# A change to a kernel

A Trainium2 kernel in raw Bass. Each change is traced through the code before it is run; then its result is given, and at the end why.

## The inputs

From the reference program:

~~~python
kernel_name = 'mk_seq_preln_d2_jaxref_r4_7ef2dd'
~~~

The reference program's inputs, by name, type and shape:

~~~text
L0_attn_x: float32 [16, 512, 256]
L0_attn_w_lhs: float32 [1, 1, 256]
L0_attn_w_rhs: float32 [1, 1, 256]
L0_ffn_kernel: bfloat16 [256, 256]
L0_ffn_input_scale: float32 [1]
L0_ffn_kernel_scale: float32 [1]
L0_ffn_bias: bfloat16 [256]
L1_attn_norm_w: float32 [256]
L1_attn_norm_b: float32 [256]
L1_attn_in_proj_w: float32 [1024, 256]
L1_attn_in_proj_b: float32 [1024]
L1_attn_conv_w: float32 [512, 1, 4]
L1_attn_conv_b: float32 [512]
L1_attn_x_proj_w: float32 [32, 512]
L1_attn_x_proj_b: float32 [32]
L1_attn_dt_proj_w: float32 [512, 512]
L1_attn_dt_proj_b: float32 [512]
L1_attn_A_log: float32 [512, 16]
L1_attn_D_param: float32 [512]
L1_attn_out_proj_w: float32 [256, 512]
L1_attn_out_proj_b: float32 [256]
L1_ffn_gate_w: float32 [8, 256]
L1_ffn_experts_gate_up: float32 [8, 704, 256]
L1_ffn_experts_down: float32 [8, 256, 352]
L1_ffn_shared_gate_w: float32 [704, 256]
L1_ffn_shared_up_w: float32 [704, 256]
L1_ffn_shared_down_w: float32 [256, 704]
L1_ffn_shared_expert_gate_w: float32 [1, 256]
~~~

## The kernel

This version passes the check below. Parts that the changes do not touch are left out, as marked.

~~~python
import concourse.bass as bass
from concourse import mybir
from contextlib import ExitStack
NB, T, D = 16, 512, 256
P = 128
TT = T // P
DC = D // P
DI = 512
MC = DI // P
NS = 16
TAPS = 4
E, I, SI = 8, 352, 704
# ... lines 13 to 16 left out
UNITS = NS * MC
# ... lines 18 to 24 left out
class Banks:
    def __init__(self, tensors, full):
        self.tensors, self.full = tensors, full
        self.fills, self.last = [0] * len(full), [None] * len(full)
        self.uses = {}
    def add(self, name, bank, *readers):
        self.uses[name] = (bank, self.fills[bank], self.last[bank], readers)
        self.fills[bank] += 1
        self.last[bank] = name
    def may_fill(self, eng, name, b, done, before):
        bank, _, last, _ = self.uses[name]
        if last:
            for sem, i in self.uses[last][3]:
                done(eng, sem, b, i)
        else:
            for sem, _ in self.uses[self.last[bank]][3]:
                before(eng, sem, b)
# ... lines 42 to 48 left out
def build(nc, a, out):
    x3_d = nc.dram_tensor("x3_scratch", (NB * T, D), fp32, kind="Internal").ap()
    x4_d = nc.dram_tensor("x4_scratch", (NB * T, D), fp32, kind="Internal").ap()
    base_d = nc.dram_tensor("base_scratch", (NB * T, D), fp32, kind="Internal").ap()
    bd = nc.dram_tensor("b_scratch", (NB * NS, T), fp32, kind="Internal").ap()
    xs_d = nc.dram_tensor("slots_in", (SLOTS_T * P, D), fp32, kind="Internal").ap()
    ys_d = nc.dram_tensor("slots_out", (SLOTS_T * P, D), fp32, kind="Internal").ap()
    top = ExitStack()
    with top:
# ... lines 58 to 60 left out
        def sem(name):
            taken.append(nc.alloc_semaphore(name=name))
            return taken[-1]
        ident = psb("ident", [P, P])
# ... lines 65 to 68 left out
        place = psb("weights", [P, DC * 2 * SI + len(SC) * D])
        w_su = place[:, 0:DC * 2 * SI].rearrange("p (c n) -> p c n", c=DC)
        w_sd = place[:, DC * 2 * SI:].rearrange("p (c n) -> p c n", c=len(SC))
        banks = [top.enter_context(nc.psum_tensor(f"bank{k}", [P, 512], fp32)) for k in range(8)]
        layers(nc, sem, a, ident, identb, oh, topw, sharew, place, w_su, w_sd, banks, x3_d, x4_d, bd, xs_d)
        nc.clear_and_free_semaphores(taken)
        nc.all_engine_barrier()
        experts(nc, sem, a, out, ident, oh, topw, sharew, w_su, w_sd, banks, x3_d, x4_d, base_d, xs_d, ys_d)
def layers(nc, sem, a, ident, identb, oh, topw, sharew, place, w_su, w_sd, banks, x3_d, x4_d, bd, xs_d):
    ctx = ExitStack()
    with ctx:
        def sb(name, shape, dt=fp32):
            return ctx.enter_context(nc.sbuf_tensor(name, shape, dt))
        w_in = place[:, 0:DC * 2 * DI].rearrange("p (c n) -> p c n", c=DC)
        w_dt = place[:, DC * 2 * DI:DC * 2 * DI + MC * DI].rearrange("p (c n) -> p c n", c=MC)
        w_x = sb("w_x", [P, MC, 2 * NS])
        w_out = sb("w_out", [P, MC, D])
        w_gate = sb("w_gate", [P, DC, E + 1])
        kern = sb("kern", [P, DC, D], bf16)
        kq = sb("kq", [P, DC, D], bf16)
        wl, wr = sb("wl", [P, DC]), sb("wr", [P, DC])
        s_in, s_k = sb("s_in", [P, 1]), sb("s_k", [P, 1])
        rs_in, rs_k, s_both = sb("rs_in", [P, 1]), sb("rs_k", [P, 1]), sb("s_both", [P, 1])
        fbias = sb("fbias", [P, D], bf16)
        nw, nb_ = sb("nw", [P, DC]), sb("nb_", [P, DC])
        in_b, in_bh = sb("in_b", [P, 2 * MC]), sb("in_bh", [P, 2 * MC])
        cw, cb = sb("cw", [P, MC, TAPS]), sb("cb", [P, MC])
# ... lines 96 to 101 stand in the diff
        iota8 = sb("iota8", [P, E])
        nought = sb("nought", [P, TT])
        x = sb("x", [P, TT, D])
        xn = sb("xn", [P, TT, D])
        st123, st5 = sb("st123", [P, TT, 6]), sb("st5", [P, TT, 6])
        mv = sb("mv", [P, 4, TT, 2])
        ve = sb("ve", [P, 4, TT])
        rstd, shift = sb("rstd", [P, 4, TT]), sb("shift", [P, 4, TT])
        r34 = sb("r34", [P, TT])
        xl, xr = sb("xl", [P, DC, T]), sb("xr", [P, DC, T])
        nmax, rsum, rinv = sb("nmax", [P, TT]), sb("rsum", [P, TT]), sb("rinv", [P, TT])
        prob = sb("prob", [P, TT, T])
        xc = sb("xc", [P, MC, TAPS - 1 + T])
        probT = xc[:, :, TAPS - 1:]
        x1 = sb("x1", [P, TT, D])
        r4T = sb("r4T", [P, DC, T])
        xb, yb = (r4T[:, k, :].bitcast(bf16).rearrange("p (t d) -> p t d", t=TT) for k in range(2))
        pf = prob[:, :, :].rearrange("p t n -> p (t n)")
        qs, qm = (pf[:, k * TT * D:(k + 1) * TT * D].rearrange("p (t d) -> p t d", t=TT) for k in range(2))
        qb = xb
        qT = sb("qT", [P, DC, T], bf16)
        x2 = sb("x2", [P, TT, D])
        res = sb("res", [P, TT, D])
        base3 = sb("base3", [P, 2, TT, D])
        r4 = xn
        zs, zt = sb("zs", [P, 2, MC, T]), prob
        cs = sb("cs", [P, MC, T])
        ch, ct = cs[:, 0:2, :], cs[:, 2:4, :]
        sp = cs
        u = sb("u", [P, 2, MC, T])
        delta, du = sb("delta", [P, 2, MC, T]), sb("du", [P, MC, T])
        bs = sb("bs", [NS, T])
        cT = sb("cT", [P, 2, TT, NS])
        bbc = sb("bbc", [P, 4, T])
        dbu = sb("dbu", [P, 4, T])
# ... lines 137 to 145 stand in the diff
        m8 = sb("m8", [P, TT, E])
        i8, f8 = sb("i8", [P, TT, E], u32), sb("f8", [P, TT, E])
        ohb = sb("ohb", [P, 2, TT, E])
        sg, sg1, sg2 = sb("sg", [P, TT]), sb("sg1", [P, TT]), sb("sg2", [P, TT])
        sems = {}
        SHARED = {"norm_stats": ["stats1", "stats2", "stats3"], "norm_mv": ["mv1", "mv2", "mv3"],
                  "norm_ve": ["ve1", "ve2", "ve3"], "norm_rstd": ["rstd1", "mean_rstd1", "shift1", "rstd2", "rstd3", "mean_rstd3", "shift3"],
                  "norm5_step": ["ve5", "rstd5", "mean_rstd5", "shift5"],
                  "inner_step": ["sq4", "mul4", "ve4", "rstd4"],
                  "q_step": ["q_scaled", "q_expo", "q_magic", "q_added", "q_rounded", "q_nan"],
                  "router_step": ["lg_ready", "lmax_ready", "lsub_ready", "lsum_ready", "lrec_ready", "score_ready", "max_ready",
                                  "idx_ready", "idxf_ready", "oh_ready", "sg1_ready", "sg2_ready"]}
        PLACE = {step: (group, i) for group, steps in SHARED.items() for i, step in enumerate(steps)}
        def S(name):
            name = PLACE.get(name, (name,))[0]
            if name not in sems:
                sems[name] = sem(name)
            return sems[name]
        PER = dict(x_loaded=1, stats5=1, mv5=1, xn_ready=1, xl_ready=DC, xr_ready=DC, neg_max=TT, prob_ready=TT,
                   inv_ready=1, probT_ready=TT, x1_ready=2, xb_ready=1, q_ready=1, qT_ready=1, yb_ready=2, yb2_ready=1,
                   x2_ready=1, res_ready=1, base_a=1, base_ready=1, r4_ready=1, r4T_ready=DC, xc_ready=MC, zh_ready=MC,
# ... lines 167 to 173 stand in the diff
                "x3_stored": 16, "x4_stored": 16}
        def done(eng, name, b, i=None):
            name, i = PLACE.get(name, (name, i))
            n, k = PER[name], UNIT.get(name, 1)
            i = n - 1 if i is None else i
            eng.wait_ge(S(name), b * (n * k) + k * (2 + i))
        def before(eng, name, b, i=0):
            name = PLACE.get(name, (name,))[0]
            n, k = PER[name], UNIT.get(name, 1)
            if isinstance(b, int) and b == 0:
                i = max(i, 0)
            eng.wait_ge(S(name), b * (n * k) + k * (1 + i))
        attn = Banks(banks[2:3], [sem("attn_full")])
        proj = Banks(banks[0:2], [sem(f"proj_full{k}") for k in range(2)])
        late = Banks(banks[3:4], [sem("late_full")])
        scan = Banks(banks[4:6], [sem(f"scan_full{k}") for k in range(2)])
        order = [(f"xT{c}", ("xr_ready", c)) for c in range(DC)]
        order += [(f"score{i}", ("neg_max", i), ("prob_ready", i)) for i in range(TT)]
        order += [(f"probT{t}", ("probT_ready", t)) for t in range(TT)] + [(f"av{k}", ("x1_ready", k)) for k in range(2)]
        order += [("qT", ("qT_ready", 0))] + [(f"ffn{k}", ("yb_ready", k)) for k in range(2)]
        for name, *readers in order:
            attn.add(name, 0, *readers)
        order = [(f"r4T{c}", ("r4T_ready", c)) for c in range(DC)] + [(f"in{MC + m}", ("zt_ready", m)) for m in range(MC)]
        order += [(f"in{m}", ("xc_ready", m)) for m in range(MC)] + [("xB", ("bs_ready", 0))]
        order += [(f"dt{m}", ("dt_raw", m)) for m in range(MC)] + [("xC", ("cT_ready", 0))]
# ... lines 199 to 205 stand in the diff
                            [(f"x4T{c}", ("x4T_ready", c)) for c in range(DC)] + [("logit", ("lg_ready", 0))]:
            late.add(name, 0, reader)
        AT = dict(
            yT=(0, 0, 2, 2), y=(1, 2, 3, 3), out=(3, 6), x3=(7, 11), stats5=12, rstd5=12, x4=13, x4T_pe=(15, 18),
            x4T=(17, 19), logit=23, lg=26, lexp=27, score=29, route=32,
            stats3=0, rstd3=0, res=1, r4=2, r4T_pe=5, r4T=6, in_z=(9, 11, 12, 14), z=(11, 13, 14, 16), zs=(14, 15, 17, 18),
            base=14, in_x=(15, 17, 19, 21), xc=(17, 19, 21, 23), tap=(18, 20, 24, 26), conv=(19, 21, 25, 27), tanh=(20, 22, 26, 28),
            u=(22, 24, 28, 30), xB_pe=31, bs=35, dt_pe=(33, 37, 43, 49), raw=(38, 42, 48, 54), cut=(40, 44, 50, 55),
            sp_exp=(41, 45, 51, 56), xC_pe=54, cT=58, sp_ln=56, delta=60,
# ... lines 215 to 221 left out
        def issue(streams, n):
            for stream in streams:
                while stream[1] <= n:
                    stream[1] = next(stream[0], END)
        def turns(eng, scans, attention_of, projections_of, late_of, weights_here=lambda: None):
            issue(spread(attention_of(0, 0)), END - 1)
            weights_here()
            streams = spread(projections_of(0, 0), attention_of(1, 1))
            for n in range(UNITS + 1):
                issue(streams, n)
# ... lines 232 to 236 left out
            with eng.Fori(0, NB // 2 - 2) as i:
                turn(i * 2 + 1, 1)
                turn(i * 2 + 2, 0)
            turn(NB - 3, 1)
            turn(NB - 2, 0, attention=False)
            turn(NB - 1, 1, projections=False, attention=False)
            issue(spread(late_of(NB - 1, 1)), END - 1)
        def db(n):
            return banks[6 + n % 2]
# ... lines 246 to 252 stand in the diff
                 (cb, a["conv_b"]), (xb_b, a["x_bb"]), (xb_c, a["x_bc"].partition_broadcast(P)),
                 (dt_b, a["dt_b"]), (dpar, a["d_param"]), (alog, a["a_log"].rearrange("(m p) s -> p m s", p=P)),
                 (out_b, a["out_b"].partition_broadcast(P)), (kern, a["kernel"].rearrange("(c p) n -> p c n", p=P))]
        large = [(w_in, a["w_in"].rearrange("(c p) n -> p c n", p=P)), (w_dt, a["w_dt"].rearrange("(c p) n -> p c n", p=P)),
                 (w_x, a["w_x"].rearrange("(c p) n -> p c n", p=P)), (w_out, a["w_out"].rearrange("(c p) n -> p c n", p=P)),
                 (w_gate, a["w_gate"].rearrange("(c p) n -> p c n", p=P))]
        def ap(t):
            return t if isinstance(t, bass.AP) else t[tuple(slice(None) for _ in t.shape)]
        def start_at_one(eng, names, bank_sems=()):
# ... lines 262 to 267 left out
        def _(sp_):
            start_at_one(sp_, list(PER), attn.full + proj.full + late.full + scan.full)
            x_v = a["x"].rearrange("b (j p) d -> p (b j) d", p=P)
            x3_v, x4_v = (d.rearrange("(g p) d -> p g d", p=P) for d in (x3_d, x4_d))
            def load(b):
                before(sp_, "x1_ready", b)
# ... lines 274 to 283 left out
            def rows(b, states):
                for s in states:
                    before(sp_, "dbu_ready", b, (s - 3) * MC)
                    sp_.dma_start(bbc[:, s % 4, :], bd[bass.ds(b * NS + s, 1), :].rearrange("a t -> (a t)").partition_broadcast(P))\
                        .then_inc(S(f"b_row{s % 4}"), 16)
            def store(b, par):
                done(sp_, "x3_ready", b)
                sp_.dma_start(x3_v[:, bass.ds(b * TT, TT), :], base3[:, par, :, :]).then_inc(S("x3_stored"), 16)
                done(sp_, "x4_ready", b)
                sp_.dma_start(x4_v[:, bass.ds(b * TT, TT), :], x4[:, :, :]).then_inc(S("x4_stored"), 16)
            def turn(b, par, with_late=True, with_load=True):
# ... lines 295 to 300 left out
                rows(b, range(8, NS))
# ... lines 302 to 316 left out
            sp_.wait_ge(S("x3_stored"), 16 * (NB + 1))
# ... lines 318 to 320 left out
        def _(pool):
# ... lines 322 to 326 left out
            g.memset(ident[:, :], 0.0).then_inc(id_zero, 1)
# ... lines 328 to 330 left out
            for m in (ident, identb):
                g.affine_select(out=m[:, :], in_=m[:, :], compare_op=ALU.not_equal, fill=1.0, base=0,
                                pattern=[[-1, P]], channel_multiplier=1).then_inc(id_ready, 1)
            g.iota(iota8[:, :], pattern=[[1, E]], base=0, channel_multiplier=0,
                   allow_small_or_imprecise_dtypes=True).then_inc(iota_ready, 1)
            def rstd_of(b, n, mvn):
                done(pool, f"mv{n}", b)
                g.tensor_tensor(ve[:, mvn, :], mv[:, mvn, :, 1], eps[:, :], ALU.add).then_inc(S(f"ve{n}"), 1)
# ... lines 339 to 343 left out
                g.tensor_tensor(shift[:, mvn, :], mv[:, mvn, :, 0], rstd[:, mvn, :], ALU.mult).then_inc(S(f"mean_rstd{n}"), 1)
                done(pool, f"mean_rstd{n}", b)
                g.tensor_tensor(shift[:, mvn, :], nought[:, :], shift[:, mvn, :], ALU.subtract).then_inc(S(f"shift{n}"), 1)
            def attention_of(b, par):
# ... lines 348 to 353 left out
                g.tensor_tensor(qb[:, :, :], qm[:, :, :], qs[:, :, :], ALU.add).then_inc(S("q_ready"), 1)
            def projections_of(b, par):
# ... lines 356 to 358 left out
                g.tensor_tensor(r34[:, :], rstd[:, 2, :], rstd[:, 2, :], ALU.mult).then_inc(S("sq4"), 1)
                done(pool, "sq4", b)
                g.tensor_tensor(r34[:, :], r34[:, :], mv[:, 2, :, 1], ALU.mult).then_inc(S("mul4"), 1)
                done(pool, "mul4", b)
                g.tensor_tensor(r34[:, :], r34[:, :], eps[:, :], ALU.add).then_inc(S("ve4"), 1)
# ... lines 364 to 366 left out
                before(pool, "x3_stored", b, -1)
                before(pool, "x4_ready", b, -1)
                done(pool, "x2_ready", b)
                for j in range(TT):
                    last = g.tensor_tensor(base3[:, par, j, :], x2[:, j, :], out_b[:, :], ALU.add)
                last.then_inc(S("base_a"), 1)
                done(pool, "base_a", b)
                done(pool, "res_ready", b)
                done(pool, "r4_ready", b)
                g.tensor_tensor(base3[:, par, :, :], base3[:, par, :, :], res[:, :, :], ALU.add).then_inc(S("base_ready"), 1)
            def late_of(b, par):
# ... lines 378 to 397 stand in the diff
        def _(act):
            f = nc.scalar.activation
            act.wait_ge(a_loaded, 16 * len(small))
            f(amat[:, :, :], alog[:, :, :], ACT.Exp).then_inc(consts, 1)
            def normed(b, n, mvn, src, dst, name):
                done(act, f"shift{n}", b)
                for j in range(TT):
                    last = f(dst[:, j, :], src[:, j, :], ACT.Identity, bias=shift[:, mvn, j:j + 1], scale=rstd[:, mvn, j:j + 1])
                last.then_inc(S(name), 1)
# ... lines 407 to 432 left out
            def projections_of(b, par):
# ... lines 434 to 449 left out
                def z_of(m):
                    proj.filled(act, f"in{MC + m}", b)
                    f(zs[:, par, m, :], proj[f"in{MC + m}"][:, :], ACT.Identity, bias=in_bh[:, MC + m:MC + m + 1], scale=0.5)\
# ... lines 453 to 458 left out
                def tap_of(m):
# ... lines 460 to 462 left out
                    else:
                        before(act, "delta_ready", b)
                    f(ch[:, m % 2, :], xc[:, m, 0:T], ACT.Identity, bias=cbh[:, m:m + 1], scale=cwh[:, m, 0:1])\
# ... lines 466 to 473 left out
                before(act, "b_stored", b)
                f(bs[:, :], proj["xB"][0:NS, :], ACT.Identity, bias=xb_b[:, 0:1]).then_inc(S("bs_ready"), 1)
                done(act, "bs_ready", b)
                act.dma_start(bd[bass.ds(b * NS, NS), :], bs[:, :]).then_inc(S("b_stored"), 16)
                def raw_of(m):
                    proj.filled(act, f"dt{m}", b)
                    f(delta[:, par, m, :], proj[f"dt{m}"][:, :], ACT.Identity, bias=dt_b[:, m:m + 1]).then_inc(S("dt_raw"), 1)
# ... lines 481 to 491 left out
            def late_of(b, par):
                yield AT["x4"]
                before(act, "x4_stored", b)
                normed(b, 5, 3, base3[:, par], x4, "x4_ready")
                for c in range(DC):
                    yield AT["x4T"][c]
                    late.filled(act, f"x4T{c}", b)
                    f(x4T[:, c, :], late[f"x4T{c}"][:, :], ACT.Copy).then_inc(S("x4T_ready"), 1)
# ... lines 500 to 503 left out
            def scans(b, par, streams):
                for n in range(UNITS):
                    s, m = divmod(n, MC)
                    if n < MC:
                        done(act, "delta_ready", b, m)
                    before(act, "scan_done", b, n - 1)
                    f(db(n)[:, :], delta[:, par, m, :], ACT.Exp, scale=amat[:, m, s:s + 1]).then_inc(S("da_ready"), 1)
                    issue(streams, n - 1)
                issue(streams, END - 1)
            turns(act, scans, attention_of, projections_of, late_of)
        @block.vector
        def _(dve):
            v = nc.vector
            dve.wait_ge(a_loaded, 16 * len(small))
            dve.wait_ge(consts, 1)
            v.tensor_scalar(amat[:, :, :], amat[:, :, :], -1.0, None, ALU.mult).then_inc(amat_ready, 1)
            v.tensor_scalar(in_bh[:, :], in_b[:, :], 0.5, None, ALU.mult).then_inc(amat_ready, 1)
            v.tensor_scalar(cwh[:, :, :], cw[:, :, :], 0.5, None, ALU.mult)
            v.tensor_scalar(cbh[:, :], cb[:, :], 0.5, None, ALU.mult)
# ... lines 523 to 528 stand in the diff
                wait(0)
                v.tensor_scalar(m.bitcast(i32), q.bitcast(i32), 0x7F800000, None, ALU.bitwise_and).then_inc(e_sem[1], 1)
                wait(1)
                v.tensor_scalar(m, m, 2.0 ** -6, 1.5 * 2.0 ** 20, ALU.max, ALU.mult).then_inc(e_sem[2], 1)
                wait(2)
                v.tensor_tensor(q, q, m, ALU.add).then_inc(e_sem[3], 1)
                wait(3)
                v.tensor_tensor(m, q, m, ALU.subtract).then_inc(e_sem[4], 1)
                wait(4)
                v.tensor_scalar(q, m, 3.4e38 / 460.0, 0.0, ALU.mult, ALU.mult).then_inc(e_sem[5], 1)
            kq_q, kq_m = qs[:, 0:DC, :], qm[:, 0:DC, :]
            to_e4m3(kern[:, :, :], rs_k[:, 0:1], kq_q, kq_m, lambda n: dve.wait_ge(kq_chain, n + 1), [kq_chain] * 6)
            dve.wait_ge(kq_chain, 6)
            v.tensor_tensor(kq[:, :, :], kq_m, kq_q, ALU.add).then_inc(kq_chain, 1)
            dve.wait_ge(kq_chain, 7)
            dve.wait_ge(zero_ready, 5)
            dve.wait_ge(iota_ready, 1)
            def stats(b, n, mvn, src):
                st = st5 if n == 5 else st123
                if n == 1:
                    before(dve, "mv1", b)
                if n == 5:
                    before(dve, "mv5", b)
# ... lines 552 to 559 left out
            def normed(b, n, mvn, src, dst, name):
                done(dve, f"rstd{n}", b)
                for j in range(TT):
                    last = v.tensor_scalar(dst[:, j, :], src[:, j, :], mv[:, mvn, j, 0:1], rstd[:, mvn, j:j + 1],
                                           ALU.subtract, ALU.mult)
                last.then_inc(S(name), 1)
            def attention_of(b, par):
# ... lines 567 to 573 left out
                for k in range(2):
# ... lines 575 to 580 left out
                    for i in (2 * k, 2 * k + 1):
                        last = v.scalar_tensor_tensor(x1[:, i, :], attn[f"av{k}"][:, (i % 2) * D:(i % 2 + 1) * D], rinv[:, i:i + 1],
                                                      x[:, i, :], ALU.mult, ALU.add)
# ... lines 584 to 595 left out
                for j in range(TT):
                    last = v.tensor_tensor(yb[:, j, :], yb[:, j, :], fbias[:, :], ALU.add)
                last.then_inc(S("yb2_ready"), 1)
                done(dve, "yb2_ready", b)
                v.tensor_tensor(x2[:, :, :], x1[:, :, :], yb[:, :, :], ALU.add).then_inc(S("x2_ready"), 1)
            def projections_of(b, par):
# ... lines 602 to 604 left out
                def conv(m):
                    done(dve, "conv_first", b, m)
                    for k in range(1, TAPS):
                        if k > 1:
                            done(dve, "conv_tap", b, (TAPS - 2) * m + k - 2)
                        v.scalar_tensor_tensor(ch[:, m % 2, :], xc[:, m, k:k + T], cwh[:, m, k:k + 1], ch[:, m % 2, :],
                                               ALU.mult, ALU.add).then_inc(S("conv_tap" if k < TAPS - 1 else "conv_ready"), 1)
                def u_of(m):
                    done(dve, "conv_tanh", b, m)
                    v.scalar_tensor_tensor(u[:, par, m, :], ct[:, m % 2, :], 1.0, ch[:, m % 2, :], ALU.add, ALU.mult).then_inc(S("u_ready"), 1)
                def zs_of(m):
                    done(dve, "zt_ready", b, m)
                    v.scalar_tensor_tensor(zs[:, par, m, :], zt[:, m, :], 1.0, zs[:, par, m, :], ALU.add, ALU.mult).then_inc(S("zs_ready"), 1)
                steps = [(AT["conv"][m], 1, conv, m) for m in range(MC)] + [(AT["u"][m], 0, u_of, m) for m in range(MC)] + \
                        [(AT["zs"][m], 2, zs_of, m) for m in range(MC)]
# ... lines 620 to 622 left out
                def cut(m):
                    done(dve, "dt_raw", b, m)
                    v.tensor_scalar(sp[:, m, :], delta[:, par, m, :], 40.0, None, ALU.min).then_inc(S("dt_min"), 1)
# ... lines 626 to 628 left out
                    step(m)
                yield AT["cT"]
                proj.filled(dve, "xC", b)
                v.tensor_tensor(cT[:, par, :, :], proj["xC"][:, 0:TT * NS].rearrange("p (t s) -> p t s", s=NS),
                                xb_c[:, :].unsqueeze(1).broadcast_to([P, TT, NS]), ALU.add).then_inc(S("cT_ready"), 1)
                yield AT["delta"]
                for m in range(MC):
                    done(dve, "dt_ln", b, m)
                    v.tensor_tensor(delta[:, par, m, :], delta[:, par, m, :], sp[:, m, :], ALU.max).then_inc(S("delta_ready"), 1)
            def late_of(b, par):
# ... lines 639 to 650 stand in the diff
                    if k == 0:
                        done(dve, "base_ready", b)
                    x3 = base3[:, par, 2 * k:2 * k + 2, :]
                    v.tensor_tensor(x3, late[f"out{k}"][:, :].rearrange("p (j d) -> p j d", j=2), x3, ALU.add).then_inc(S("x3_ready"), 1)
                yield AT["stats5"]
                done(dve, "x3_ready", b)
                stats(b, 5, 3, base3[:, par])
                yield AT["lg"]
                late.filled(dve, "logit", b)
# ... lines 660 to 663 left out
                v.tensor_tensor(lsub[:, :, :], lg[:, :, 0:E], lmax[:, :].unsqueeze(2).broadcast_to([P, TT, E]), ALU.subtract)\
# ... lines 665 to 667 left out
                v.tensor_reduce(lsum[:, :], lexp[:, :, :], AX.X, ALU.add).then_inc(S("lsum_ready"), 1)
# ... lines 669 to 671 left out
                v.tensor_tensor(score[:, :, :], lexp[:, :, :], lrec[:, :].unsqueeze(2).broadcast_to([P, TT, E]), ALU.mult)\
# ... lines 673 to 696 left out
                v.tensor_scalar(sg1[:, :], sg[:, :], 1.0, None, ALU.add).then_inc(S("sg1_ready"), 1)
# ... lines 698 to 701 left out
            def scans(b, par, streams):
                def add_state(s, t):
                    scan.filled(dve, f"hT{s}.{t}", b)
                    hT, c = scan[f"hT{s}.{t}"], cT[:, par, t, s:s + 1]
                    if s == 0:
                        v.tensor_scalar(acc[:, t, :], hT[:, :], c, None, ALU.mult).then_inc(S("acc_ready"), 1)
                    else:
                        done(dve, "acc_ready", b, (s - 1) * TT + t)
                        v.scalar_tensor_tensor(acc[:, t, :], hT[:, :], c, acc[:, t, :], ALU.mult, ALU.add).then_inc(S("acc_ready"), 1)
                done(dve, "cT_ready", b)
                for n in range(UNITS):
                    s, m = divmod(n, MC)
                    issue(streams, n)
                    done(dve, "da_ready", b, n)
                    done(dve, "dbu_ready", b, n)
                    if m == 0 and s >= 2:
                        scan.filled(dve, f"hT{s - 2}.{TT - 1}", b)
                    v.tensor_tensor_scan(h[:, s % 2, m, :], db(n)[:, :], dbu[:, n % 4, :], 0.0, ALU.mult, ALU.add)\
                        .then_inc(S("scan_done"), 1)
                    if n >= LAG:
                        add_state(*divmod(n - LAG, TT))
                for k in range(UNITS - LAG, UNITS):
                    add_state(*divmod(k, TT))
                issue(streams, END - 1)
            turns(dve, scans, attention_of, projections_of, late_of, lambda: dve.wait_ge(xs_zeroed, 16 * (SLOTS_T // 2)))
        @block.tensor
        def _(pe):
            mm, tr = nc.tensor.matmul, nc.tensor.transpose
            pe.wait_ge(id_ready, 2)
            def attention_of(b, par):
                for c in range(DC):
                    yield AT["xT"][c]
                    done(pe, "xn_ready", b)
                    attn.may_fill(pe, f"xT{c}", b, done, before)
                    for j in range(TT):
                        last = tr(attn[f"xT{c}"][:, j * P:(j + 1) * P], xn[:, j, c * P:(c + 1) * P], ident[:, :])
                    last.then_inc(attn.fill_sem(f"xT{c}"), 1)
                for i in range(TT):
# ... lines 740 to 743 left out
                    attn.may_fill(pe, f"score{i}", b, done, before)
                    for c in range(DC):
                        last = mm(attn[f"score{i}"][:, :], xl[:, c, i * P:(i + 1) * P], xr[:, c, :], start=c == 0, stop=c == DC - 1)
                    last.then_inc(attn.fill_sem(f"score{i}"), 1)
                for t in range(TT):
# ... lines 749 to 751 left out
                    attn.may_fill(pe, f"probT{t}", b, done, before)
                    for i in range(TT):
                        last = tr(attn[f"probT{t}"][:, i * P:(i + 1) * P], prob[:, i, t * P:(t + 1) * P], ident[:, :])
                    last.then_inc(attn.fill_sem(f"probT{t}"), 1)
                for k in range(2):
# ... lines 757 to 759 left out
                    attn.may_fill(pe, f"av{k}", b, done, before)
                    for i in (2 * k, 2 * k + 1):
                        if i % 2:
                            yield AT["av"][k] + 1
                        for t in range(TT):
                            last = mm(attn[f"av{k}"][:, (i % 2) * D:(i % 2 + 1) * D], probT[:, t, i * P:(i + 1) * P], xn[:, t, :],
# ... lines 766 to 769 left out
                attn.may_fill(pe, "qT", b, done, before)
                qp = attn["qT"][:, :].bitcast(bf16)
                for c in range(DC):
                    for j in range(TT):
                        last = tr(qp[:, c * T + j * P:c * T + (j + 1) * P], qb[:, j, c * P:(c + 1) * P], identb[:, :])
                last.then_inc(attn.fill_sem("qT"), 1)
                if isinstance(b, int) and b == 0:
                    pe.wait_ge(kq_chain, 7)
                for k in range(2):
                    yield AT["ffn_pe"][k]
                    done(pe, "qT_ready", b)
                    attn.may_fill(pe, f"ffn{k}", b, done, before)
                    for j in (2 * k, 2 * k + 1):
                        for c in range(DC):
                            last = mm(attn[f"ffn{k}"][:, (j % 2) * D:(j % 2 + 1) * D], qT[:, c, j * P:(j + 1) * P], kq[:, c, :],
                                      start=c == 0, stop=c == DC - 1)
                    last.then_inc(attn.fill_sem(f"ffn{k}"), 1)
            def projections_of(b, par):
                yield AT["r4T_pe"]
                done(pe, "r4_ready", b)
                for c in range(DC):
                    proj.may_fill(pe, f"r4T{c}", b, done, before)
                    for j in range(TT):
                        last = tr(proj[f"r4T{c}"][:, j * P:(j + 1) * P], r4[:, j, c * P:(c + 1) * P], ident[:, :])
                    last.then_inc(proj.fill_sem(f"r4T{c}"), 1)
                for m, at in [(MC + m, AT["in_z"][m]) for m in range(MC)] + [(m, AT["in_x"][m]) for m in range(MC)]:
# ... lines 796 to 798 left out
                    proj.may_fill(pe, f"in{m}", b, done, before)
                    for c in range(DC):
                        if c:
                            yield at + 0.5
                        last = mm(proj[f"in{m}"][:, :], w_in[:, c, m * P:(m + 1) * P], r4T[:, c, :], start=c == 0, stop=c == DC - 1)
# ... lines 804 to 806 left out
                proj.may_fill(pe, "xB", b, done, before)
                for k in range(MC):
                    if k == 2:
                        yield AT["xB_pe"] + 1
                    last = mm(proj["xB"][0:NS, :], w_x[:, k, 0:NS], u[:, par, k, :], start=k == 0, stop=k == MC - 1)
                last.then_inc(proj.fill_sem("xB"), 1)
                for m in range(MC):
                    yield AT["dt_pe"][m]
                    proj.may_fill(pe, f"dt{m}", b, done, before)
                    for k in range(MC):
                        if k:
                            yield AT["dt_pe"][m] + k
                        last = mm(proj[f"dt{m}"][:, :], w_dt[:, k, m * P:(m + 1) * P], u[:, par, k, :], start=k == 0, stop=k == MC - 1)
                    last.then_inc(proj.fill_sem(f"dt{m}"), 1)
                yield AT["xC_pe"]
                proj.may_fill(pe, "xC", b, done, before)
                for t in range(TT):
                    for k in range(MC):
                        last = mm(proj["xC"][:, t * NS:(t + 1) * NS], u[:, par, k, t * P:(t + 1) * P], w_x[:, k, NS:2 * NS],
                                  start=k == 0, stop=k == MC - 1)
                last.then_inc(proj.fill_sem("xC"), 1)
            def late_of(b, par):
                for m in range(MC):
# ... lines 830 to 838 stand in the diff
                    if k == 0:
                        done(pe, "y3_ready", b)
                    late.may_fill(pe, f"out{k}", b, done, before)
                    for j in (2 * k, 2 * k + 1):
                        if j % 2:
                            yield AT["out"][k] + 1
                        for m in range(MC):
                            last = mm(late[f"out{k}"][:, (j % 2) * D:(j % 2 + 1) * D], zs[:, par, m, j * P:(j + 1) * P], w_out[:, m, :],
                                      start=m == 0, stop=m == MC - 1)
                    last.then_inc(late.fill_sem(f"out{k}"), 1)
                for c in range(DC):
                    yield AT["x4T_pe"][c]
                    if c == 0:
                        done(pe, "x4_ready", b)
                    late.may_fill(pe, f"x4T{c}", b, done, before)
                    for j in range(TT):
                        last = tr(late[f"x4T{c}"][:, j * P:(j + 1) * P], x4[:, j, c * P:(c + 1) * P], ident[:, :])
                    last.then_inc(late.fill_sem(f"x4T{c}"), 1)
                yield AT["logit"]
                done(pe, "x4T_ready", b)
                late.may_fill(pe, "logit", b, done, before)
                for j in range(TT):
                    for c in range(DC):
                        last = mm(late["logit"][:, j * (E + 1):(j + 1) * (E + 1)], x4T[:, c, j * P:(j + 1) * P], w_gate[:, c, :],
                                  start=c == 0, stop=c == DC - 1)
                last.then_inc(late.fill_sem("logit"), 1)
            def scans(b, par, streams):
                def transpose_state(s, t):
                    if t == 0:
                        done(pe, "scan_done", b, s * MC + MC - 1)
                    scan.may_fill(pe, f"hT{s}.{t}", b, done, before)
                    for m in range(MC):
                        last = tr(scan[f"hT{s}.{t}"][:, m * P:(m + 1) * P], h[:, s % 2, m, t * P:(t + 1) * P], ident[:, :])
                    last.then_inc(scan.fill_sem(f"hT{s}.{t}"), 1)
                for n in range(UNITS):
# ... lines 874 to 877 left out
                    issue(streams, n)
                for t in range(TT):
                    transpose_state(NS - 1, t)
                issue(streams, END - 1)
            turns(pe, scans, attention_of, projections_of, late_of, lambda: pe.wait_ge(w_loaded, 16 * len(large)))
def experts(nc, sem, a, out, ident, oh, topw, sharew, w_su, w_sd, banks, x3_d, x4_d, base_d, xs_d, ys_d):
    ctx = ExitStack()
    with ctx:
        def sb(name, shape, dt=fp32):
            return ctx.enter_context(nc.sbuf_tensor(name, shape, dt))
        def sems(name):
            return [sem(f"{name}{k}") for k in range(2)]
# ... lines 890 to 892 left out
        w_dn = sb("w_dn", [P, E, len(IC), D])
# ... lines 894 to 909 left out
        xrow = sb("xrow", [P, ND, D])
        w_loaded = sem("ew_loaded")
        waited = sem("waited_")
        tri_made, ones_made, tst_made, both_made = sem("tri_made"), sem("ones_made"), sem("tst_made"), sem("both_made")
        counted, chain, pos_ready = sem("counted"), sem("pos_chain"), sem("pos_ready")
        row_in = [sem(f"row_in{k}") for k in range(ND)]
        idx_copied = [sem(f"idx_copied{k}") for k in range(ND)]
        row_free = [sem(f"row_free{k}") for k in range(ND)]
        dispatched = [sem(f"dispatched{k}") for k in range(ND)]
        xe, xeT = sb("xe", [P, 2, D]), sb("xeT", [P, 2, DC, P])
        gt, gg, hh = sb("gt", [P, 2, I]), sb("gg", [P, 2, I]), sb("hh", [P, 2, I])
        hT = sb("hT", [P, 2, len(IC), P])
        ye = sb("ye", [P, 2, D])
# ... lines 923 to 925 left out
        xs, x3s, xsT = sb("xs", [P, 2, D]), sb("x3s", [P, 2, 2, D]), sb("xsT", [P, 2, 2, DC, P])
        sht, shg = sb("sht", [P, len(SC), 2, P]), sb("shg", [P, len(SC), 2, P])
        shh = sb("shh", [P, 2, len(SC), 2, P])
        sbase = sb("sbase", [P, 2, D])
        xs_in, x3s_in = sems("xs_in"), sems("x3s_in")
        xs_T, xsT_ready, sg_full, sht_ready, shg_ready, su_full, shh_ready, sd_full, sbase_ready, sbase_out = (sem(n) for n in (
            "xs_T", "xsT_ready", "sg_full", "sht_ready", "shg_ready", "su_full", "shh_ready", "sd_full", "sbase_ready", "sbase_out"))
        ids = sb("ids", [P, ND, 2], u32)
        bse, y1s, y2s, s1, fin = (sb(n, [P, ND, D]) for n in ("bse", "y1s", "y2s", "s1", "fin"))
        ids_ready, base_in, y1_in, y2_in, s1_ready, fin_ready, stored = (
            [sem(f"{n}{k}") for k in range(ND)] for n in ("ids_ready", "base_in", "y1_in", "y2_in", "s1_ready", "fin_ready", "stored"))
# ... lines 937 to 949 left out
        with nc.Block() as block:
# ... lines 951 to 996 left out
            def _(pe):
# ... lines 998 to 1002 left out
                mm, tr = nc.tensor.matmul, nc.tensor.transpose
                pe.wait_ge(pos_ready, 1)
                def rows_in(p, par, i):
                    pe.wait_ge(xs_in[par], i * 16 + 16)
                    pe.wait_ge(xsT_ready, p + 1)
                    for k in range(2):
                        for c in range(DC):
                            last = tr(banks[6][:, (k * DC + c) * P:(k * DC + c + 1) * P], xs[:, k, c * P:(c + 1) * P], ident[:, :])
                    last.then_inc(xs_T, 1)
                def gate_up(p, par):
                    pe.wait_ge(xsT_ready, p + 2)
                    for half, full, read in ((0, sg_full, shg_ready), (1, su_full, shh_ready)):
                        pe.wait_ge(read, p + 1)
                        for n, (at, size) in enumerate(SC):
                            for c in range(DC):
                                last = mm(banks[half * 3 + n // 2][0:size, (n % 2) * 2 * P:(n % 2 + 1) * 2 * P],
# ... lines 1019 to 1022 left out
                def down(p, par):
                    pe.wait_ge(shh_ready, p + 2)
                    pe.wait_ge(sbase_ready, p + 2)
                    for k in range(2):
                        for n, (at, size) in enumerate(SC):
                            last = mm(banks[7][:, k * D:(k + 1) * D], shh[0:size, par, n, k, :], w_sd[0:size, n, :],
# ... lines 1029 to 1080 left out
            def _(dve):
# ... lines 1082 to 1087 left out
                v.tensor_tensor(both[:, :, :], oh[:, 0, :, :], oh[:, 1, :, :], ALU.add).then_inc(both_made, 1)
# ... lines 1089 to 1091 left out
                for e in range(E):
                    last = v.tensor_tensor_scan(run[:, :, e], ones[:, :], cnt[:, :, e], 0.0, ALU.mult, ALU.add)
                link(last)
                link(v.tensor_scalar(padf[:, :], run[:, NT - 1, :], float(P - 1), None, ALU.add))
# ... lines 1096 to 1098 left out
                link(v.tensor_tensor_scan(ends[:, :], ones[:, 0:E], padded[:, :], 0.0, ALU.mult, ALU.add))
                link(v.tensor_tensor(offs[:, :], ends[:, :], padded[:, :], ALU.subtract))
                link(v.tensor_tensor(slot[:, :, :], run[:, :, :], cnt[:, :, :], ALU.subtract))
                link(v.tensor_tensor(slot[:, :, :], slot[:, :, :], banks[0][:, :].rearrange("p (t e) -> p t e", e=E), ALU.add))
                link(v.tensor_tensor(slot[:, :, :], slot[:, :, :], offs[:, :].unsqueeze(1).broadcast_to([P, NT, E]), ALU.add))
                for w in range(2):
                    link(v.tensor_tensor(prod[:, :, :], slot[:, :, :], oh[:, w, :, :], ALU.mult))
                    link(v.tensor_reduce(posf[:, w, :], prod[:, :, :], AX.X, ALU.add))
# ... lines 1107 to 1109 left out
                for e in range(1, E - 1):
                    link(v.scalar_tensor_tensor(eid[:, :], tstart[:, :], ends[0:1, e:e + 1], eid[:, :], ALU.is_ge, ALU.add))
                link(v.tensor_copy(eidi[:, :], eid[:, :]))
                def hidden(p, par):
                    dve.wait_ge(shh_ready, p + 1)
                    for j, at, rows, n in PIECES:
                        dve.wait_ge(sht_ready, p * 3 + j + 1)
                        last = v.scalar_tensor_tensor(piece(shg, j, at, rows, n), piece(sht, j, at, rows, n), 1.0,
                                                      in_bank(banks[j], at, rows, n), ALU.add, ALU.mult)
                    last.then_inc(shg_ready, 1)
                    dve.wait_ge(shg_ready, p + 2)
                    for j, at, rows, n in PIECES:
                        dve.wait_ge(su_full, p * 3 + j + 1)
                        last = v.scalar_tensor_tensor(piece(shh[:, par], j, at, rows, n), piece(shg, j, at, rows, n), 0.5,
                                                      in_bank(banks[3 + j], at, rows, n), ALU.mult, ALU.mult)
                    last.then_inc(shh_ready, 1)
                def base(p, par, i):
# ... lines 1127 to 1129 left out
                    for k in range(2):
                        last = v.scalar_tensor_tensor(sbase[:, k, :], banks[7][:, k * D:(k + 1) * D], sharew[:, bass.ds(p * 2 + k, 1)],
                                                      x3s[:, par, k, :], ALU.mult, ALU.add)
# ... lines 1133 to 1144 left out
        with nc.Block() as block:
# ... lines 1146 to 1172 left out
            def _(pe):
                mm, tr = nc.tensor.matmul, nc.tensor.transpose
                def expert_of(k, i):
                    return pe.value_load(eidi[0:1, bass.ds(i * 2 + k, 1)], min_val=0, max_val=E - 1)
                def rows_in(k, i):
                    pe.wait_ge(xe_in[k], i * 16 + 16)
                    pe.wait_ge(ye_ready[k], i + 1)
                    for c in range(DC):
                        last = tr(banks[4 + k][:, c * P:(c + 1) * P], xe[:, k, c * P:(c + 1) * P], ident[:, :])
                    last.then_inc(xe_T[k], 1)
                def gate_up(k, i):
# ... lines 1184 to 1186 left out
                    for half, full in ((0, g_full), (1, u_full)):
                        for c in range(DC):
                            last = mm(banks[2 * k + half][:, 0:I], xeT[:, k, c, :],
# ... lines 1190 to 1192 left out
                def hidden(k, i):
                    pe.wait_ge(hh_ready[k], i + 2)
                    pe.wait_ge(hT_ready[k], i + 1)
                    for n, (at, size) in enumerate(IC):
                        last = tr(banks[6 + k][0:size, n * P:(n + 1) * P], hh[:, k, at:at + size], ident[:, :])
                    last.then_inc(h_T[k], 1)
                def down(k, i):
                    e = expert_of(k, i)
                    pe.wait_ge(hT_ready[k], i + 2)
                    for n, (at, size) in enumerate(IC):
                        last = mm(banks[4 + k][:, 0:D], hT[0:size, k, n, :],
# ... lines 1204 to 1208 left out
            def _(act):
                f = nc.scalar.activation
                def rows_in(k, i):
                    act.wait_ge(xe_T[k], i + 2)
                    f(xeT[:, k, :, :], banks[4 + k][:, 0:D].rearrange("p (c n) -> p c n", c=DC), ACT.Copy).then_inc(xeT_ready[k], 1)
# ... lines 1214 to 1220 left out
                def result(k, i):
                    act.wait_ge(y_full[k], i + 2)
                    act.wait_ge(ye_out[k], i * 16 + 16)
                    f(ye[:, k, :], banks[4 + k][:, 0:D], ACT.Copy).then_inc(ye_ready[k], 1)
# ... lines 1225 to 1230 left out
            def _(dve):
                v = nc.vector
                with dve.Fori(0, SLOTS_T // 2) as t:
                    for k in range(2):
                        dve.wait_ge(gt_ready[k], t + 2)
                        v.scalar_tensor_tensor(gg[:, k, :], gt[:, k, :], 1.0, banks[2 * k][:, 0:I], ALU.add, ALU.mult)\
# ... lines 1237 to 1239 left out
                        v.scalar_tensor_tensor(hh[:, k, :], gg[:, k, :], 0.5, banks[2 * k + 1][:, 0:I], ALU.mult, ALU.mult)\
                            .then_inc(hh_ready[k], 1)
        flat = out.rearrange("b t d -> (b t) d")
        with nc.Block() as block:
# ... lines 1244 to 1268 left out
            def _(dve):
                v = nc.vector
                with dve.Fori(0, NT // ND) as t:
                    for k in range(ND):
                        dve.wait_ge(base_in[k], t * 16 + 16)
                        dve.wait_ge(y1_in[k], t * 16 + 16)
                        v.scalar_tensor_tensor(s1[:, k, :], y1s[:, k, :], wcol(topw, t * ND + k, 0), bse[:, k, :], ALU.mult, ALU.add)\
# ... lines 1276 to 1279 left out
                        v.scalar_tensor_tensor(fin[:, k, :], y2s[:, k, :], wcol(topw, t * ND + k, 1), s1[:, k, :], ALU.mult, ALU.add)\
# ... lines 1281 to 1291 left out
def kernel(L0_attn_x, L0_attn_w_lhs, L0_attn_w_rhs, L0_ffn_kernel, L0_ffn_input_scale, L0_ffn_kernel_scale, L0_ffn_bias,
# ... lines 1293 to 1301 left out
    def column(vec):
        return np.asarray(vec).reshape(-1, P).T
    given = dict(
# ... lines 1305 to 1307 left out
        w_x=t(L1_attn_x_proj_w), x_bb=np.asarray(L1_attn_x_proj_b)[:NS].reshape(NS, 1), x_bc=np.asarray(L1_attn_x_proj_b)[NS:],
# ... lines 1309 to 1319 left out
    out = nc.dram_tensor("out", (NB, T, D), fp32, kind="ExternalOutput").ap()
# ... lines 1321 to 1323 left out
~~~

## The check

Each version is built for the chip and then run in the instruction-level simulator with its race detector on. The run must end, and the outputs must be finite and agree with the reference within bounds. A version can fail by a data race, a semaphore race, a deadlock, NaN or inf, wrong values, a read of memory that it has not written, or a refusal by the build. The simulator fills memory that was never written with NaN and refuses most reads of bytes that still belong to an earlier tile. The race detector takes semaphore waits and drains, with what follows from them, as order. Queue order serves between TensorE's matmuls and transposes, except in the row-tile case below; on another engine it does not order a compute instruction's write after an earlier compute instruction's read, whatever the distance. It also counts as data races, when nothing orders them, two engines on one PSUM bank and 32-partition quadrant, reads included; two matmuls from different row tiles of one tiling mode into one bank and quadrant; and two Pool instructions in which different Q7 cores both read or both write the same 16 partitions, the cores being counted from each operand's start partition. A wait on an engine's compute instruction covers its earlier compute instructions. Most reads of SBUF or PSUM bytes last written under another tensor's name are refused, padding included.

## Change 1, to the kernel above

~~~diff
--- before.py
+++ after.py
@@ -96,6 +96,7 @@
         cwh, cbh = sb("cwh", [P, MC, TAPS]), sb("cbh", [P, MC])
         xb_b, xb_c = sb("xb_b", [NS, 1]), sb("xb_c", [P, NS])
         dt_b, dpar = sb("dt_b", [P, MC]), sb("dpar", [P, MC])
+        ddiag = sb("ddiag", [P, MC, P])
         alog, amat = sb("alog", [P, MC, NS]), sb("amat", [P, MC, NS])
         out_b = sb("out_b", [P, D])
         half, eps = sb("half", [P, TT]), sb("eps", [P, TT])
@@ -137,9 +138,8 @@
         h = sb("h", [P, 2, MC, T])
         acc = sb("acc", [P, TT, DI])
         zero = acc[:, 0, :]
-        y2 = sb("y2", [P, 2, T])
         x4 = sb("x4", [P, TT, D])
-        x4T = y2
+        x4T = sb("x4T", [P, DC, T])
         lg = sb("lg", [P, TT, E + 1])
         lmax, lsum, lrec = sb("lmax", [P, TT]), sb("lsum", [P, TT]), sb("lrec", [P, TT])
         lsub, lexp, score = sb("lsub", [P, TT, E]), sb("lexp", [P, TT, E]), sb("score", [P, TT, E])
@@ -167,7 +167,7 @@
                    zt_ready=MC, zs_ready=MC, conv_first=MC, conv_tap=MC * (TAPS - 2), conv_ready=MC, conv_tanh=MC,
                    u_ready=MC, dt_raw=MC, dt_min=MC, dt_exp=MC, dt_ln=MC, delta_ready=MC, du_ready=MC, bs_ready=1,
                    b_stored=1, cT_ready=1, b_row0=4, b_row1=4, b_row2=4, b_row3=4, da_ready=UNITS, dbu_ready=UNITS,
-                   scan_done=UNITS, acc_ready=NS * TT, y2_ready=MC, y3_ready=MC, x3_ready=2, x3_stored=1, x4_ready=1,
+                   scan_done=UNITS, acc_ready=NS * TT, y3_ready=MC, x3_ready=2, x3_stored=1, x4_ready=1,
                    x4_stored=1, x4T_ready=DC, lexp_ready=1, sg_ready=1, routed=1,
                    **{group: len(steps) for group, steps in SHARED.items()})
         UNIT = {"x_loaded": 16, "b_stored": 16, "b_row0": 16, "b_row1": 16, "b_row2": 16, "b_row3": 16,
@@ -199,7 +199,7 @@
         for n, (name, *readers) in enumerate(order):
             proj.add(name, n % 2, *readers)
         order = [(f"hT{s}.{t}", ("acc_ready", s * TT + t)) for s in range(NS) for t in range(TT)]
-        order += [(f"yT{m}", ("y2_ready", m)) for m in range(MC)]
+        order += [(f"yT{m}", ("y3_ready", m)) for m in range(MC)]
         for n, (name, *readers) in enumerate(order):
             scan.add(name, n % 2, *readers)
         for name, reader in [(f"out{k}", ("x3_ready", k)) for k in range(2)] + \
@@ -246,7 +246,7 @@
         w_loaded, w_sloaded, a_loaded, zero_ready, xs_zeroed = sem("w_loaded"), sem("w_sloaded"), sem("a_loaded"), sem("zero_ready"), sem("xs_zeroed")
         waited = sem("waited")
         id_zero, id_ready, iota_ready = sem("id_zero"), sem("id_ready"), sem("iota_ready")
-        consts, kq_chain, amat_ready = sem("consts"), sem("kq_chain"), sem("amat_ready")
+        consts, kq_chain, amat_ready, diag_ready = sem("consts"), sem("kq_chain"), sem("amat_ready"), sem("diag_ready")
         small = [(wl, a["w_lhs"]), (wr, a["w_rhs"]), (s_in, a["s_in"].partition_broadcast(P)),
                  (s_k, a["s_k"].partition_broadcast(P)), (fbias, a["fbias"].partition_broadcast(P)), (nw, a["norm_w"]),
                  (nb_, a["norm_b"]), (in_b, a["in_b"]), (cw, a["conv_w"].rearrange("(m p) a k -> p m (a k)", p=P)),
@@ -378,20 +378,19 @@
                 yield AT["rstd5"]
                 rstd_of(b, 5, 3)
             def scans(b, par, streams):
-                for n in range(0, UNITS, 2):
+                for n in range(UNITS):
                     s, m = divmod(n, MC)
                     if n < MC:
                         if n == 0:
                             before(pool, "dbu_ready", b)
-                        done(pool, "delta_ready", b, m + 1)
-                        g.tensor_tensor(du[:, m:m + 2, :], delta[:, par, m:m + 2, :], u[:, par, m:m + 2, :], ALU.mult).then_inc(S("du_ready"), 2)
-                        done(pool, "du_ready", b, m + 1)
+                        done(pool, "delta_ready", b, m)
+                        g.tensor_tensor(du[:, m, :], delta[:, par, m, :], u[:, par, m, :], ALU.mult).then_inc(S("du_ready"), 1)
+                        done(pool, "du_ready", b, m)
                     if m == 0:
                         done(pool, f"b_row{s % 4}", b, s // 4)
-                    before(pool, "scan_done", b, n - 2)
-                    g.tensor_tensor(dbu[:, m:m + 2, :], du[:, m:m + 2, :], bbc[:, s % 4, :].unsqueeze(1).broadcast_to([P, 2, T]),
-                                    ALU.mult).then_inc(S("dbu_ready"), 2)
-                    issue(streams, n - 2)
+                    before(pool, "scan_done", b, n - 3)
+                    g.tensor_tensor(dbu[:, n % 4, :], du[:, m, :], bbc[:, s % 4, :], ALU.mult).then_inc(S("dbu_ready"), 1)
+                    issue(streams, n - 3)
                 issue(streams, END - 1)
             turns(pool, scans, attention_of, projections_of, late_of)
         @block.scalar
@@ -523,6 +522,10 @@
             v.tensor_tensor(s_both[:, :], s_in[:, :], s_k[:, :], ALU.mult)
             v.reciprocal(rs_in[:, :], s_in[:, :])
             v.reciprocal(rs_k[:, :], s_k[:, :]).then_inc(amat_ready, 1)
+            dve.wait_ge(id_ready, 2)
+            for m in range(MC):
+                last = v.tensor_scalar(ddiag[:, m, :], ident[:, :], dpar[:, m:m + 1], None, ALU.mult)
+            last.then_inc(diag_ready, 1)
             dve.wait_ge(amat_ready, 3)
             def to_e4m3(x_in, scale, q, m, wait, e_sem):
                 v.tensor_scalar(q, x_in, scale, None, ALU.mult).then_inc(e_sem[0], 1)
@@ -639,12 +642,7 @@
                 for m in range(MC):
                     yield AT["y"][m]
                     scan.filled(dve, f"yT{m}", b)
-                    if m >= 2:
-                        done(dve, "y3_ready", b, m - 2)
-                    v.scalar_tensor_tensor(y2[:, m % 2, :], u[:, par, m, :], dpar[:, m:m + 1], scan[f"yT{m}"][:, :], ALU.mult, ALU.add)\
-                        .then_inc(S("y2_ready"), 1)
-                    done(dve, "y2_ready", b, m)
-                    v.tensor_tensor(zs[:, par, m, :], y2[:, m % 2, :], zs[:, par, m, :], ALU.mult).then_inc(S("y3_ready"), 1)
+                    v.tensor_tensor(zs[:, par, m, :], scan[f"yT{m}"][:, :], zs[:, par, m, :], ALU.mult).then_inc(S("y3_ready"), 1)
                 for k in range(2):
                     yield AT["x3"][k]
                     late.filled(dve, f"out{k}", b)
@@ -830,9 +828,13 @@
                     yield AT["yT"][m]
                     if m == 0:
                         done(pe, "acc_ready", b)
+                        if isinstance(b, int) and b == 0:
+                            pe.wait_ge(diag_ready, 1)
                     scan.may_fill(pe, f"yT{m}", b, done, before)
+                    mm(scan[f"yT{m}"][:, :], ddiag[:, m, :], u[:, par, m, :], start=True, stop=False)
                     for t in range(TT):
-                        last = tr(scan[f"yT{m}"][:, t * P:(t + 1) * P], acc[:, t, m * P:(m + 1) * P], ident[:, :])
+                        last = mm(scan[f"yT{m}"][:, t * P:(t + 1) * P], acc[:, t, m * P:(m + 1) * P], ident[:, :], start=False,
+                                  stop=t == TT - 1, is_transpose=True, skip_group_check=True)
                     last.then_inc(scan.fill_sem(f"yT{m}"), 1)
                 for k in range(2):
                     yield AT["out"][k]
~~~

### Trace

1. The hunks in order.
 - `ddiag` [P, MC, P] fp32 is added (2048 bytes per partition).
 - `y2` goes, and `x4T` becomes its own [P, DC, T] tensor instead of an alias.
 - `y2_ready` leaves `PER`.
 - The reader of `yT{m}` (banks 4 and 5) becomes `y3_ready`.
 - The semaphore `diag_ready` is added.
 - The Pool scan loop goes from pairs to single units, touching `du`, `dbu`, `du_ready`, `dbu_ready` and `scan_done`.
 - DVE builds `ddiag` from `ident` and `dpar`.
 - The DVE y step becomes a single multiply out of PSUM.
 - PE fills `yT{m}` with one matmul of `ddiag` and `u`, then four transposes with `start=False`.

2. Space. The `y2` to `x4T` swap is neutral at 4096 bytes, so growth is 2048. Sum for the old version:
 - Top level: `place` is (2816 + 6*256)*4 = 17408 and `ident` 512. `identb`, `oh`, `topw` and `sharew` are declared in left-out lines. By their uses they are about 256, 4096, 512 and 256. Subtotal about 23040.
 - Weights and constants up to `nought`: about 9232.
 - `x` to `prob`, with the statistics: 8768 + 8192 + 8192 = 25152.
 - `xc` 8240, `x1` 4096, `r4T` 4096, `qT` 2048, `x2` and `res` 8192, `base3` 8192: running 60016.
 - `zs` 16384, `cs` 8192, `u` 16384, `delta` 16384, `du` 8192: 125552.
 - `bs` 2048, `cT` 512, `bbc` and `dbu` 16384, `h` 16384, `acc` 8192: 169072.
 - `y2` 4096, `x4` 4096, router tensors 1264: 178528.

 The old total is about 210800 and the new one about 212848. The Trainium skill's SBUF page gives 224 KiB less 16 KiB of scratch, about 208 KiB = 212992. Against that figure the unpadded sum fits by 144 bytes. Rounding small tensors to 32 bytes would add about 600 and exceed the limit. The printed code shows no such rounding, and the top-level shapes are inferred, so this stays an open risk.

3. Does `ddiag` read initialised data? DVE has waited `a_loaded` for all of `small`, which holds `dpar`. `dve.wait_ge(id_ready, 2)` covers both `affine_select` calls, hence `ident`. All four [P, P] blocks are written under the name `ddiag`. Pool's printed setup for `ident` waits for nothing from DVE, so no cycle is seen there. The scalar operand is a [P, 1] fp32 SBUF column, which is legal.

4. Does PE wait for `ddiag`? The wait stands under `if isinstance(b, int) and b == 0` in `late_of`. The closing `late_of(NB - 1, 1)` after `turn(NB - 1, 1, ...)` suggests that late work lags one turn. Batch 0 would then be handled in the loop's first turn, with `b` a register expression, and the wait might never be issued. The body of `turn` is left out. The order exists anyway: PE issues `pe.wait_ge(kq_chain, 7)` in `attention_of(0, 0)`, and the seventh `kq_chain` increment is a DVE instruction after the `ddiag` writes. `done(pe, "acc_ready", b)` also waits on later DVE work. A wait on an engine's compute instruction covers its earlier compute instructions, so the read is ordered even if `diag_ready` is never waited on. Its single increment then meets no wait to race with.

5. Values. `mm(yT, ddiag[:, m, :], u[:, par, m, :])` gives diag(D).T @ u, which is `dpar * u` in [channel, time], 512 fp32 columns, exactly one bank. The transposes add `acc[:, t, mP:(m+1)P].T` on columns tP to (t+1)P, the same layout. The sum is what `y2` held. K and M are 128, so there is one row tile.

6. Does an fp32 transpose with `start=False` add? The Trainium skill's PSUM page restricts never accumulating to transposes of 1- or 2-byte elements. It says that a matmul without `first_mm` adds where the bit is set. The opening matmul has `start=True` over all 512 columns and 128 partitions, so it sets every bit. Each of the four transposes covers its own 128 columns once, hence one add per element. Operands and output are fp32. No later `start=True` reaches that bank until the next use. `skip_group_check=True` is given on the transposes. What becomes of the group opened by `stop=False` is not printed, so a little risk remains.

7. Bank reuse. There are 64 `hT` uses, then yT0 in bank 4, yT1 in 5, yT2 in 4, yT3 in 5. Before yT2, `may_fill` waits `done(pe, "y3_ready", b, 0)`, value 4b+2, given by the DVE multiply that reads yT0. yT3 waits 4b+3. yT0 waits `acc_ready` 62 and yT1 waits 63. hT0.0 of the next batch has no earlier use, so it does `before(pe, "y3_ready", b+1)`, value 4(b+1)+1, which is all four multiplies of batch b. The new matmul comes after `may_fill`, so no bank conflict remains. Schedule: PE issues yT at 0, 0, 2, 2 and DVE multiplies at 1, 2, 3, 3. yT3 needs the y step of slot 2, which needs only yT1 from slot 0. No cycle appears.

8. `u` is now read late by PE. Who overwrites it? Batch b+2 has the same `par`, and `u_of` runs on DVE from slot 22. The y steps at slots 1 to 3 already waited for `yT{m}` filled, whose increment sits on the last transpose, after the matmul that read `u`. The matmul's own read follows `acc_ready`, after the DVE writes of `u` for batch b. Both directions are ordered.

9. The removed `y2_ready` wait also ordered DVE's read of `zs` behind DVE's `zs_of`. Is that read stale now? `scan.filled(dve, f"yT{m}", b)` waits on PE, which waited for the batch's last `acc_ready`. That is a DVE instruction later than `zs_of` for b, so order follows transitively. The in-place multiply takes one PSUM input and one SBUF input, within the skill's limit of one PSUM tensor input for VectorE.

10. `x4T` alone. ACT writes `x4T` after `late.filled(x4T{c})`, whose PE transposes follow the previous batch's logit matmuls. PE completes in order, so the earlier reads are over. Both chunks are written before `done(pe, "x4T_ready", b)`.

11. Pool at n: `before(pool, "scan_done", b, n - 3)` waits 64b+n-2, which is scan n-4 done, the last reader of slot `n % 4`.
 - n=0, b=0: clamped to 1, already met.
 - n=0, b>0: scan 60 of the earlier batch, the right slot.
 - n=3, b>0: 64b+1, all of the earlier batch. n=30: scan 26. n=63: scan 59.

 `du_ready` gains 1 each for m=0..3, total 4, and `dbu_ready` gains 64, both equal to `PER`. `before(pool, "dbu_ready", b)` at n=0 still protects `du`, and each `du` is waited on with `done(..., m)`. Pool cores keep the same partitions in each pair of instructions.

12. Can `issue(streams, n - 3)` deadlock? A Pool item at position p is issued after unit p+3, which needs scan p-1. DVE needing that item at q >= p has finished scans through q-1. While Pool waits in item p, DVE already has `dbu` through p+3. `rows` needs only units of state s-4. No cycle results.

13. No printed line yields a race, hang or wrong value. The riskiest new access is the PE read of `ddiag` and `u`, closed by `kq_chain` 7 and `acc_ready` before it and by the `yT{m}` fill wait after it. The main remaining danger is a build refusal for space, with a margin near 144 bytes before any padding. The lesser one is the handling of accumulating transposes. The forecast is a pass.

Verdict before the run: it passes the check (chance of passing: 71 in 100).

### Result

The version was refused by the build.

~~~text
AssertionError: ran out of SBUF while allocating tensor i8 (dt.uint32[128, 4, 8]); need 128B, have 0B (base=229344, top=229344)
  line 1323, in kernel: build(nc, aps, out)
  line 73, in build: layers(nc, sem, a, ident, identb, oh, topw, sharew, place, w_su, w_sd, banks, x3_d, x4_d, bd, xs_d)
  line 147, in layers: i8, f8 = sb("i8", [P, TT, E], u32), sb("f8", [P, TT, E])
  line 81, in sb: return ctx.enter_context(nc.sbuf_tensor(name, shape, dt))
~~~

## Why change 1 failed

Another version passed the same check. Against the failing version:

~~~diff
--- before.py
+++ after.py
@@ -84,7 +84,8 @@
         w_x = sb("w_x", [P, MC, 2 * NS])
         w_out = sb("w_out", [P, MC, D])
         w_gate = sb("w_gate", [P, DC, E + 1])
-        kern = sb("kern", [P, DC, D], bf16)
+        x4T = sb("x4T", [P, DC, T])
+        kern = x4T[:, 0, 0:DC * D // 2].bitcast(bf16).rearrange("p (c n) -> p c n", c=DC)
         kq = sb("kq", [P, DC, D], bf16)
         wl, wr = sb("wl", [P, DC]), sb("wr", [P, DC])
         s_in, s_k = sb("s_in", [P, 1]), sb("s_k", [P, 1])
@@ -139,7 +140,6 @@
         acc = sb("acc", [P, TT, DI])
         zero = acc[:, 0, :]
         x4 = sb("x4", [P, TT, D])
-        x4T = sb("x4T", [P, DC, T])
         lg = sb("lg", [P, TT, E + 1])
         lmax, lsum, lrec = sb("lmax", [P, TT]), sb("lsum", [P, TT]), sb("lrec", [P, TT])
         lsub, lexp, score = sb("lsub", [P, TT, E]), sb("lexp", [P, TT, E]), sb("score", [P, TT, E])
@@ -831,10 +831,10 @@
                         if isinstance(b, int) and b == 0:
                             pe.wait_ge(diag_ready, 1)
                     scan.may_fill(pe, f"yT{m}", b, done, before)
-                    mm(scan[f"yT{m}"][:, :], ddiag[:, m, :], u[:, par, m, :], start=True, stop=False)
                     for t in range(TT):
-                        last = mm(scan[f"yT{m}"][:, t * P:(t + 1) * P], acc[:, t, m * P:(m + 1) * P], ident[:, :], start=False,
-                                  stop=t == TT - 1, is_transpose=True, skip_group_check=True)
+                        part = scan[f"yT{m}"][:, t * P:(t + 1) * P]
+                        mm(part, ddiag[:, m, :], u[:, par, m, t * P:(t + 1) * P], start=True, stop=False)
+                        last = mm(part, acc[:, t, m * P:(m + 1) * P], ident[:, :], start=False, stop=True, is_transpose=True)
                     last.then_inc(scan.fill_sem(f"yT{m}"), 1)
                 for k in range(2):
                     yield AT["out"][k]
~~~

Change 1 adds `ddiag = sb("ddiag", [P, MC, P])`: 4 × 128 × 4 = 2048 bytes per partition. The split of `x4T` from `y2` is neutral at 4096 bytes. SBUF tensors are taken in program order, so the overflow falls on a late and small one: `i8` needs 128 B with `base=229344, top=229344`.

Still to come at that point are `i8` 128, `f8` 128, `ohb` 256 and three `sg` tensors of 16. The shortfall is therefore 560 bytes, or 608 if each `sg` takes 32. That is less than the 2048 added, which agrees with the kernel before the change fitting.

The deciding rule is the allocator's `top`, given by the message. The first two hunks of the repair remove the fault. `kern` ([P, 2, 256] bf16, 1024 bytes) becomes a view of the first 256 fp32 columns of `x4T[:, 0]`, and `x4T` is declared earlier at an unchanged size. The 1024 bytes saved exceed the shortfall. This is a real cure: the printed uses of `kern` are its load in the list `small` and the setup call of `to_e4m3`, and `x4T` is written only in `late_of`.

On a chip. The build refuses this version, so no program exists and nothing reaches a chip.

The trace in hindsight. Step 2 went wrong, and step 13 built on it. Step 2 formed an unpadded total of about 212848 against 212992 and said that rounding "would add about 600 and exceed the limit". It then left the rounding undecided, and step 13 forecast a pass on "a margin near 144 bytes before any padding".

The addends recount correctly. Rounding each tensor to 32 bytes adds 592 (24 of it for `w_gate`, 140 for the five [P, 1] scale tensors, 144 for the nine [P, TT] tensors from `nmax` to `lrec` and `sg` to `sg2`), giving 213440, over 212992 by 448.

The limit was slightly off too. `top` is 32 bytes below 224 KiB, which leaves at most 212960 if the skill's 16 KiB scratch is taken off. The message does not show the rounding itself. With many 4- to 16-byte tensors, a 144-byte margin could not carry a pass.

To carry over. When a new tensor in a nearly full SBUF leaves a margin of a few hundred bytes, add the total with every small tensor rounded up to 32 bytes. If that total passes the limit, forecast a refusal.
